# A change to a kernel

A Trainium2 kernel in Tile. Each change is traced through the code before it is run; then its result is given, and at the end why.

## The inputs

From the reference program:

~~~python
kernel_name = 'mk_gnn_resnorm_d2_gnn_r32_04fd47'
~~~

The reference program's inputs, by name, type and shape:

~~~text
x: float32 [3125, 128]
src: int32 [100000]
dst: int32 [100000]
edge_attr_16: float32 [100000, 16]
edge_type_4: int32 [100000]
L0_gnn_W: float32 [128, 128]
L0_gnn_b: float32 [128]
L1_gnn_rel_emb: float32 [4, 8]
L1_gnn_W_l: float32 [4, 128, 512]
L1_gnn_b_l: float32 [4, 512]
L1_gnn_W_r: float32 [4, 128, 512]
L1_gnn_b_r: float32 [4, 512]
L1_gnn_W_e: float32 [4, 24, 512]
L1_gnn_att: float32 [4, 4, 128]
L1_gnn_bias: float32 [4, 128]
L1_gnn_gate: float32 [4]
L1_gnn_g1: float32 [128]
L1_gnn_bt1: float32 [128]
L1_gnn_g2: float32 [128]
L1_gnn_bt2: float32 [128]
L1_gnn_Wf1: float32 [128, 256]
L1_gnn_bf1: float32 [256]
L1_gnn_Wf2: float32 [256, 128]
L1_gnn_bf2: float32 [128]
~~~

## The kernel

This version passes the check below. Parts that the changes do not touch are left out, as marked.

~~~python
from contextlib import ExitStack
import concourse.bass as bass
import concourse.tile as tile
from concourse import mybir
from concourse.bass import ds
from concourse.masks import make_identity
from concourse._compat import with_exitstack
F32 = mybir.dt.float32
I32 = mybir.dt.int32
U16 = mybir.dt.uint16
BF16 = mybir.dt.bfloat16
AF = mybir.ActivationFunctionType
OP = mybir.AluOpType
AX = mybir.AxisListType
ENG = mybir.EngineType
PSUM = bass.MemoryType.PSUM
DRAM = bass.MemoryType.DRAM
P = 128
# ... lines 19 to 21 left out
R = 4
H = 4
HC = H * F
# ... lines 25 to 33 left out
NT = (E + NK * (P - 1)) // P
NTC = -(-NT // P)
PW = 2 + DE
TW = HC + H
BIG = 1.0e30
# ... lines 39 to 43 left out
def general(ctx: ExitStack, tc: tile.TileContext, a, out):
# ... lines 45 to 47 left out
    dram = ctx.enter_context(tc.tile_pool(name="dram", bufs=1, space=DRAM))
# ... lines 49 to 54 left out
        return bass.AP(tensor=src.tensor, offset=src.offset, ap=[[0, parts], [1, n]])
# ... lines 56 to 69 left out
    with tc.tile_pool(name="srt", bufs=1) as srt, tc.tile_pool(name="srt2", bufs=3) as srt2, \
            tc.tile_pool(name="srtp", bufs=1, space=PSUM) as srtp:
# ... lines 72 to 100 left out
        nc.vector.scalar_tensor_tensor(key_b, blk, float(R), typ_i, op0=OP.mult, op1=OP.add)
# ... lines 102 to 196 left out
    edges = ctx.enter_context(tc.tile_pool(name="edges", bufs=1))
    sp = edges.tile([P, NT, PW], F32, name="sp")
    nc.sync.dma_start(sp, sorted_d.rearrange("(p t) w -> p t w", p=P))
    def src_of(t):
        return bass.IndirectOffsetOnAxis(ap=sp[:, t, 0:1].bitcast(I32), axis=0)
    h_all = edges.tile([NB, NBLK, F], F32, name="h_all")
    with tc.tile_pool(name="l0c", bufs=1) as l0c, tc.tile_pool(name="l0", bufs=4) as l0, \
            tc.tile_pool(name="l0p", bufs=4, space=PSUM) as l0p:
# ... lines 205 to 240 left out
    with tc.tile_pool(name="m0c", bufs=1) as m0c, tc.tile_pool(name="m0", bufs=3) as m0, \
            tc.tile_pool(name="m0p", bufs=2, space=PSUM) as m0p:
# ... lines 243 to 248 left out
        for b in range(NBLK):
# ... lines 250 to 255 left out
            lb = nc.values_load(last0_i[0:1, b:b + 1], engines=[ENG.SP], min_val=0, max_val=NT,
# ... lines 257 to 289 left out
    with tc.tile_pool(name="tbc", bufs=1) as tbc, tc.tile_pool(name="tb", bufs=2) as tb, \
            tc.tile_pool(name="tbp", bufs=2, space=PSUM) as tbp:
# ... lines 292 to 301 left out
        with nc.allow_non_contiguous_dma(reason="32 values"):
# ... lines 303 to 322 left out
        for b in range(NBLK):
# ... lines 324 to 327 left out
            row = tb.tile([NB, R, TW], F32, name="row")
# ... lines 329 to 336 left out
    with tc.tile_pool(name="at", bufs=3) as at, tc.tile_pool(name="atp", bufs=1, space=PSUM) as atp:
        T = {}
        accp = at.tile([NB, TW], F32, name="acc1", bufs=4)
# ... lines 340 to 384 left out
        def stage_d(t):
# ... lines 386 to 389 left out
            tm = at.tile([NB, H], F32, name="tm")
# ... lines 391 to 422 left out
            acc = at.tile([NB, TW], F32, name="acc1", bufs=4)
# ... lines 424 to 438 left out
    with tc.tile_pool(name="fc", bufs=1) as fc, tc.tile_pool(name="fw", bufs=1) as fw, \
            tc.tile_pool(name="fp", bufs=2, space=PSUM) as fp:
        def row(name, n, parts=NB):
# ... lines 442 to 468 left out
        with nc.allow_non_contiguous_dma(reason="256 values"):
# ... lines 470 to 558 left out
WA = 32
WQ = 64
TT = 784
TR = 112
TC = TT // TR
GT = 8
NGR = TT // GT
NQ = TT // 4
NP = 3200
NB2 = NP // P
NPW = NP + WQ
XW = HC + H
RW = 4 * P + 2
LO = -1.0e28
class Ordered:
    def __init__(self, tc, engine):
        self.tc, self.engine, self.last = tc, engine, None
    def __getattr__(self, name):
        f = getattr(self.engine, name)
        def issue(*args, **kw):
            ins = f(*args, **kw)
            if self.last is not None:
                self.tc.add_manual_dep(ins.ins, self.last,
                                       mybir.DependencyInfo(mybir.DependencyClass.NoSync, mybir.DependencyReason.DATA),
                                       reason="order of issue")
# ... lines 584 to 586 left out
def behind(b):
    return min(NQ, -(-int(TT * (P * (b + 1) / N) ** 0.5 + 6) // 4))
UD, ND, SHI = 52, 240, NB2
# ... lines 590 to 605 left out
def windows(ctx: ExitStack, tc: tile.TileContext, a, out, flag):
    nc = tc.nc
    cst = ctx.enter_context(tc.tile_pool(name="cst", bufs=1))
    dram = ctx.enter_context(tc.tile_pool(name="fdram", bufs=1, space=DRAM))
    S = {}
    seg_d = S["seg_d"] = dram.tile([TT, P], BF16, name="seg_d")
# ... lines 612 to 617 stand in the diff
    ident = cst.tile([P, P], F32, name="f_ident")
    loc_e = cst.tile([P, TT], BF16, name="loc_e")
    src_e = S["xli_e"] = cst.tile([P, TT], I32, name="src_e")
    typ_e = cst.tile([P, TT], BF16, name="typ_e")
    d0_i = S["d0_i"] = cst.tile([1, TT], I32, name="d0_i")
    tb = S["tb"] = cst.tile([16, 2 * TT + 1], BF16, name="tb")
    tk = S["tk"] = cst.tile([16, 2 * TT], BF16, name="tk")
    ns2 = S["ns2"] = cst.tile([16, 2 * TT], BF16, name="ns2")
    iw = cst.tile([P, P], F32, name="iw")
# ... lines 627 to 634 stand in the diff
    make_identity(nc, ident)
    nc.gpsimd.iota(iw, pattern=[[1, P]], base=0, channel_multiplier=0, allow_small_or_imprecise_dtypes=True)
    nc.gpsimd.iota(pid, pattern=[[0, 1]], base=0, channel_multiplier=1)
    nc.gpsimd.iota(ir, pattern=[[1, R]], base=0, channel_multiplier=0, allow_small_or_imprecise_dtypes=True)
    def bcast(src, n, parts):
        return bass.AP(tensor=src.tensor, offset=src.offset, ap=[[0, parts], [1, n]])
    def of_tile(t, col):
        return bass.IndirectOffsetOnAxis(ap=col[:, t:t + 1], axis=0)
# ... lines 643 to 646 left out
    def onehot8(pool, g, w, ve=nc.vector):
        o = pool.tile([P, GT, w], F32, name="oh")
        ve.tensor_tensor(o, loc_e[:, g * GT:(g + 1) * GT].unsqueeze(2).to_broadcast([P, GT, w]),
                         iw[:, :w].unsqueeze(1).to_broadcast([P, GT, w]), op=OP.is_equal)
        return o
    def ints(pool, name, op, v, op2=None, v2=None):
        t = pool.tile([P, 1], I32, name=name)
        nc.vector.tensor_scalar(t, pid, v, v2, op0=op, op1=op2) if op2 else \
            nc.vector.tensor_scalar(t, pid, v, None, op0=op)
        f = pool.tile([P, 1], F32, name=name + "f")
        nc.vector.tensor_copy(f, t)
# ... lines 658 to 663 stand in the diff
        dc_i = l0c.tile([1, UD], I32, name="dc_i")
        ic = l0c.tile([P, 12 * SHI], BF16, name="ic")
        il = l0c.tile([P, P], BF16, name="il")
        pool = Ordered(tc, nc.gpsimd)
        def gather(t):
            pool.indirect_dma_start(out=xg[:, t % XG, :F], out_offset=None, in_=a["x"], in_offset=of_tile(t, src_e))
        with tc.tile_pool(name="pr", bufs=1) as pr, tc.tile_pool(name="prp", bufs=2, space=PSUM) as prp:
# ... lines 671 to 698 left out
            thr = pr.tile([1, NQ], F32, name="thr")
            nc.vector.memset(thr, 0.0)
            for b in range(NB2):
                if behind(b) < NQ:
# ... lines 703 to 709 left out
            nc.vector.tensor_copy(il, iw)
# ... lines 711 to 726 left out
            for k, t1 in ((2, 4 * UP), (4, 4 * UQ)):
# ... lines 728 to 730 left out
                nc.vector.tensor_tensor(df, v0[:, :, 0:1].to_broadcast([TC, TR // k, k]), v0, op=OP.subtract)
# ... lines 732 to 734 left out
            rfl = pr.tile([16, 3, TT], F32, name="rfl")
            nc.sync.dma_start(rfl.rearrange("p i t -> p (i t)"),
                              bass.AP(tensor=fl_d.tensor, offset=fl_d.offset, ap=[[0, 16], [1, 3 * TT]]))
# ... lines 738 to 742 left out
            nc.vector.tensor_tensor(loc, dst, wt.unsqueeze(2).to_broadcast([TR, TC, P]), op=OP.subtract)
            to_e(loc_e, loc)
            lastt = E // P
            assert E - lastt * P == 32
            nc.vector.memset(loc_e[32:64, lastt:], -1.0)
            nc.vector.memset(loc_e[64:, lastt:], -1.0)
            nc.vector.memset(loc_e[:, lastt + 1:], -1.0)
            nc.vector.tensor_copy(d0_i, rB[0:1])
# ... lines 751 to 758 stand in the diff
            rm = pr.tile([TR, TC, RW], BF16, name="rm")
            b, k, f, l = (rm[:, :, o:o + P] for o in (0, P + 2, 2 * P + 2, 3 * P + 2))
            nc.vector.memset(k[:, :, 0:1], 0.0)
            nc.vector.tensor_tensor(k[:, :, 1:], dst[:, :, 1:], dst[:, :, :P - 1], op=OP.is_equal)
            nc.vector.tensor_scalar(b, k, 1.0, BIG, op0=OP.subtract, op1=OP.mult)
            nc.vector.memset(rm[:, :, P:P + 2], -BIG)
            nsr = pr.tile([TR, TC], F32, name="nsr")
            nc.vector.tensor_tensor(nsr, dst[:, :, 0], dst[:, :, P - 1], op=OP.not_equal)
            nc.vector.tensor_tensor(src, dst, dst[:, :, 0:1].to_broadcast([TR, TC, P]), op=OP.is_equal)
            nc.vector.tensor_tensor(f, src, nsr.unsqueeze(2).to_broadcast([TR, TC, P]), op=OP.mult)
            nc.vector.tensor_tensor(l, dst, dst[:, :, P - 1:].to_broadcast([TR, TC, P]), op=OP.is_equal)
# ... lines 770 to 772 left out
            sj = pr.tile([1, TT], F32, name="sj")
            def count(j, n):
                nc.vector.tensor_reduce(bad[0:1, j:j + 1], sj[:, :n], AX.X, OP.add)
            for j, (w, x, y) in enumerate((
                    (W, rF[0:1], rL[0:1]), (WQ - WW + 1, rF4[:, :, 0], rF4[:, :, 3]),
# ... lines 778 to 786 left out
            nc.vector.tensor_tensor(sj[:, :TT - 1], rF[0:1, 1:], rL[0:1, :TT - 1], op=OP.is_lt)
            count(5, TT - 1)
            nc.vector.tensor_tensor(sj[:, :NGR - 2], rF[0:1, 2 * GT::GT], rL[0:1, GT - 1:TT - 2 * GT:GT], op=OP.is_le)
            count(6, NGR - 2)
            nc.vector.tensor_tensor(sj[:, :NQ], rF4[:, :, 0], thr, op=OP.is_lt)
            count(7, NQ)
# ... lines 793 to 795 left out
            nc.vector.tensor_reduce(bs, bp, AX.X, OP.add)
            nc.vector.tensor_scalar(flag, bs, 0.0, None, op0=OP.is_gt)
            lk = pr.tile([16, TT, 2], F32, name="lk")
            nc.vector.memset(lk[:, 0, 0:1], 0.0)
            nc.vector.tensor_tensor(lk[:, 1:, 0], rF[:, 1:], rL[:, :TT - 1], op=OP.is_equal)
            nc.vector.tensor_tensor(lk[:, :, 1], rF, rL, op=OP.is_equal)
            lkf = lk.rearrange("p t i -> p (t i)")
            nc.vector.tensor_scalar(tb[:, :2 * TT], lkf, 1.0, BIG, op0=OP.subtract, op1=OP.mult)
            nc.vector.memset(tb[:, 2 * TT:], -BIG)
# ... lines 805 to 808 left out
        with tc.tile_pool(name="m0c", bufs=1) as m0c, tc.tile_pool(name="l0", bufs=2) as l0, \
                tc.tile_pool(name="l0e", bufs=1) as l0e, tc.tile_pool(name="m0", bufs=2) as m0, \
                tc.tile_pool(name="l0p", bufs=1, space=PSUM) as l0p, \
                tc.tile_pool(name="m0p", bufs=1, space=PSUM) as m0p:
            pe, ve, act, sp = (Ordered(tc, e) for e in (nc.tensor, nc.vector, nc.scalar, nc.sync))
            jobs = {}
            def at_step(s, eng, f):
                jobs.setdefault((s, eng), []).append(f)
# ... lines 817 to 819 left out
            arow = l0e.tile([R * H, F], F32, name="arow")
# ... lines 821 to 824 left out
            fb = wl.rearrange("p r w -> p (r w)")[:, :TT]
# ... lines 826 to 828 left out
            ones = l0e.tile([P, P], F32, name="fones")
            nc.vector.memset(ones, 1.0)
            p2 = l0e.tile([P, 2], F32, name="p2")
            p1_ = ints(l0e, "p1_", OP.logical_shift_right, 1)
            for i in range(2):
                nc.vector.tensor_scalar(p2[:, i:i + 1], p1_, float(i), None, op0=OP.is_equal)
# ... lines 835 to 840 stand in the diff
                        p0 = r * 2 * DE + i * DE
                        sp.dma_start(we[p0:p0 + DE], a["L1_gnn_W_e"][r, 0:DE, :])
                        sp.dma_start(attr[p0:p0 + DE], bcast(a["L1_gnn_att"][r], HC, DE))
                sp.dma_start(arow, a["L1_gnn_att"].rearrange("r h c -> (r h) c"))
            def load_table_weights():
                sp.dma_start(w0, a["L0_gnn_W"])
                sp.dma_start(b0, bcast(a["L0_gnn_b"], F, P))
                sp.dma_start(wl[:, :, :HC], a["L1_gnn_W_l"].rearrange("r f h -> f r h"))
                sp.dma_start(wr, a["L1_gnn_W_r"].rearrange("r f h -> f r h"))
                with nc.allow_non_contiguous_dma(reason="32 values"):
                    sp.dma_start(cr[0:DR, :], a["L1_gnn_rel_emb"].rearrange("r d -> d r"))
            def edge_weights():
                act.activation(weh, we, AF.Copy)
                ve.tensor_sub(wel, we, weh.bitcast(F32))
                ve.tensor_mul(attr, attr, we)
                v2 = l0e.tile([P, H], F32, name="v2")
                ve.tensor_reduce(v2, attr.rearrange("p (h c) -> p h c", h=H), AX.X, OP.add)
# ... lines 858 to 880 stand in the diff
                n = row.shape[-1]
                hi = m0.tile([1, 2, XW], F32R, name="xh", bufs=3)
                act.activation(hi[:, 0, :n], row, AF.Copy)
                ve.tensor_sub(hi[:, 1, :n], row, hi[:, 0, :n].bitcast(F32))
                for i in range(2):
                    sp.dma_start(cbl[p0 + i:p0 + i + 1, r, :n].bitcast(F32), hi[:, i, :n].bitcast(F32))
            def linear_weights(r):
                def f():
                    at_ = m0.tile([P, HC], F32, name="xf")
                    sp.dma_start(at_, bcast(a["L1_gnn_att"][r], HC, P))
                    row = m0.tile([1, XW], F32, name="xlr", bufs=3)
                    sp.dma_start(row[:, :HC], bcast(a["L1_gnn_b_l"][r], HC, 1))
                    for w in (wl[:, r], row):
# ... lines 894 to 896 left out
                        ve.tensor_reduce(w[:, HC:XW], tmp[:n].rearrange("p (h c) -> p h c", h=H), AX.X, OP.add)
                        ve.tensor_scalar(w[:, HC:XW], w[:, HC:XW], SLOPE, None, op0=OP.mult)
                    halves(r, 0, row)
                return f
            def constant(r):
                def f():
                    cw = m0.tile([P, HC], F32, name="xf")[:DR + 1]
                    sp.dma_start(cw[0:DR], a["L1_gnn_W_e"][r, DE:DE + DR, :])
                    sp.dma_start(cw[DR:DR + 1], bcast(a["L1_gnn_b_r"][r], HC, 1))
                    cp = bank().rearrange("p a b -> p (a b)")[0:1]
                    pe.matmul(cp, cr[:, r:r + 1], cw, start=True, stop=True)
                    halves(r, 2, cp)
                return f
            p5, p31 = ints(l0e, "p5", OP.logical_shift_right, 5), ints(l0e, "p31", OP.bitwise_and, 31)
            for i, f in enumerate([edge_weights] +
                                  [linear_weights(r) for r in range(R)] +
                                  [constant(r) for r in range(R)]):
                at_step(3 + i, "ve", f)
            ees, erows = {}, {}
            def load_chunk(c):
                rows = erows[c] = l0e.tile([TR, P * DE], F32, name="earow")
                v = a["edge_attr_16"].rearrange("e d -> (e d)")
                w = P * DE
                o = c * TR * w
                full = min(TR, (E * DE - o) // w)
                if full < TR:
                    ve.memset(rows, 0.0)
                sp.dma_start(rows[:full], v[o:o + full * w].rearrange("(p x) -> p x", x=w))
                if full < TR:
                    rest = E * DE - o - full * w
                    sp.dma_start(rows[full:full + 1, :rest],
                                 v[o + full * w:E * DE].rearrange("(q x) -> q x", q=1))
            def turn_chunk(c, k0):
                if k0 == 0:
                    ees[c] = l0.tile([P, TR, 2, DE], F32, name="ee")
# ... lines 932 to 935 left out
                hi = ee[:, :, 0, k0:k0 + 4]
                tv = tp.rearrange("p k t -> p t k")
                act.activation(hi.bitcast(F32R), tv, AF.Copy)
                ve.tensor_sub(ee[:, :, 1, k0:k0 + 4], tv, hi)
            QC = TR // 4
            NS = NQ - UD
            def turned_at(f):
                return f * (NS - 6) // (NQ // 4)
            def step_of(u):
                return turned_at(u // 4)
            load_chunk(0)
            sp.dma_start(fb, bcast(fl_d[2:3, :], TT, P))
            places()
            load_edge_weights()
            load_table_weights()
            for k0 in range(0, DE, 4):
                turn_chunk(0, k0)
            for c in range(1, TC):
                at_step(step_of(QC * (c - 1) + 3), "sp", lambda c=c: load_chunk(c))
                for k0 in range(0, DE, 4):
                    at_step(step_of(QC * c) - 6 + k0 // 4, "ve", lambda c=c, k0=k0: turn_chunk(c, k0))
            X = {}
            def onehot4(u):
                o = X["oh", u] = l0.tile([P, 4, WA], F32, name="oh", bufs=3)
                ve.tensor_tensor(o, loc_e[:, 4 * u:4 * u + 4].unsqueeze(2).to_broadcast([P, 4, WA]),
                                 iw[:, :WA].unsqueeze(1).to_broadcast([P, 4, WA]), op=OP.is_equal)
            def turned(us):
                mp = bank()
# ... lines 964 to 973 stand in the diff
            def sums0(u):
                o = X.pop(("oh", u))
                sg = l0p.tile([P, F + 1], F32, name="sg")
                for i in range(4):
                    t = 4 * u + i
                    pe.matmul(sg[i * WA:(i + 1) * WA], o[:, i], xg[:, t % XG], start=True, stop=True)
                    if t + XG < TT:
                        gather(t + XG)
                X["sg", u] = sg
            def out_copy(u):
                g = X["sgs", u] = l0.tile([P, F + 1], F32, name="sgs")
                act.activation(g, X.pop(("sg", u)), AF.Copy)
            def spread0(u):
                q = X["ohq", u] = l0.tile([P, WQ], F32, name="ohq")
                ve.tensor_scalar(q, iw[:, :WQ], rv[:, u:u + 1], None, op0=OP.is_equal)
            def out0(u):
                g, q = X.pop(("sgs", u)), X.pop(("ohq", u))
                fo = X["fo", u] = l0p.tile([P, 2, WQ], F32, name="fo")
                pe.matmul(fo[:, 0], g[:, :F], q, start=True, stop=True)
                pe.matmul(fo[:, 1], g[:, F:].to_broadcast([P, P]), q, start=True, stop=True)
            def add0(u):
                n = node(4 * u, ENG.DVE)
                ve.tensor_tensor(acc0[:, :, ds(n, WQ)], acc0[:, :, ds(n, WQ)], X.pop(("fo", u)), op=OP.add)
            A = l0e.tile([P, SHI, ND + 12], F32, name="A")
            lo_f = l0e.tile([P, TD], F32, name="lo_f")
            c_f = l0e.tile([P, TD], F32, name="c_f")
            tmp_i = l0e.tile([P, TD], I32, name="tmp_i")
# ... lines 1001 to 1010 left out
            def count(u):
                w = counted(u)
                cn = l0p.tile([P, SHI, w], F32, name="dn")
                for i in range(4):
                    t = 4 * u + i
                    ol = l0.tile([P, P], BF16, name="ol", bufs=4)
                    ve.tensor_scalar(ol, il, lo_f[:, t:t + 1], None, op0=OP.is_equal)
                    oc = l0.tile([P, SHI * w], BF16, name="oc", bufs=4)
                    ve.tensor_scalar(oc, ic[:, :SHI * w], c_f[:, t:t + 1], None, op0=OP.is_equal)
                    pe.matmul(cn.rearrange("p a b -> p (a b)"), ol, oc, start=(i == 0), stop=(i == 3))
                X["cn", u] = cn
            def count_add(u):
                n = nc.values_load(dc_i[0:1, u:u + 1], engines=[ENG.DVE], min_val=0, max_val=ND - 1,
                                   skip_runtime_bounds_check_because="a node's number, bounded")
                v = A[:, :, ds(n, counted(u))]
                ve.tensor_tensor(v, v, X.pop(("cn", u)), op=OP.add)
# ... lines 1027 to 1033 left out
            def counted_sums(k):
                if k == 0:
                    X["dn"] = l0p.tile([P, 2, ND], F32, name="dn")
                pe.matmul(X["dn"][:, 0], X.pop(("xc", k)), A[:, k, :ND], start=(k == 0), stop=False,
                          skip_group_check=True)
                if k == SHI - 2:
                    X["as"] = l0e.tile([P, ND], F32, name="as")
# ... lines 1041 to 1057 left out
            def block(b, s):
# ... lines 1059 to 1066 left out
                def mean():
                    mw = m0p.tile([P, F + 1], F32, name="mw")
# ... lines 1069 to 1093 left out
                    htp = m0p.tile([P, F], F32, name="mw")
                    pe.transpose(htp, d["y0"], ident)
                    act.activation(new("ht", [P, F], 2), htp, AF.Copy)
                def tables():
                    xa = m0p.tile([P, R, H], F32, name="mw")
                    pe.matmul(xa, two[:, 0], cbl[:, :, HC:], start=True, stop=False)
                    pe.matmul(xa, d["ht"], wl[:, :, HC:], start=False, stop=True)
                    for r in range(R):
                        xp, xq = (m0p.tile([P, HC], F32, name="xp", bufs=3) for _ in range(2))
# ... lines 1103 to 1105 left out
                        xl = d["xl", r] = m0.tile([P, XW], F32, name="xlr", bufs=3)
                        xh = d["xh", r] = m0.tile([P, 2, HC], F32R, name="xh", bufs=3)
                        act.activation(xh[:, 0], xq, AF.Copy)
                        act.activation(xl[:, :HC], xp, AF.Copy)
                        act.activation(xl[:, HC:], xa[:, r], AF.Copy)
                        d["xq", r] = xq
                def half(r):
                    xh = d["xh", r]
                    sp.dma_start(xl_v[b][:, r], d["xl", r])
                    ve.tensor_sub(xh[:, 1], d["xq", r], xh[:, 0].bitcast(F32))
                    sp.dma_start(xr_v[b][:, r], xh.bitcast(F32).rearrange("p s w -> p (s w)"))
                at_step(s, "ve", take)
                at_step(s + 1, "ve", mean)
                at_step(s + 2, "act", lambda: act.activation(d["ng"], d["ng"], AF.Exp))
                at_step(s + 3, "ve", stats)
                at_step(s + 4, "act", lambda: act.activation(d["mv"][:, 1:2], d["mv"][:, 1:2], AF.Sqrt))
                at_step(s + 5, "ve", scaled)
                at_step(s + 6, "ve", turn)
                at_step(s + 7, "burst", tables)
                for r in range(R):
                    at_step(s + 8, "half", lambda r=r: half(r))
            for b in range(NB2):
                block(b, max(behind(b) - UD, C2 + 4 * b if b * P < ND else 0) + 1)
            at_step(NS, "ve", rows_of_sources)
            for f in range(NQ // 4):
                at_step(turned_at(f), "edges", range(4 * f, 4 * f + 4))
            last = max(s for s, _ in jobs)
            onehot4(UD)
            for s in range(last + 1):
                u = UD + s
                for f in jobs.pop((s, "sp"), []):
                    f()
                if UD < u <= NQ:
                    out_copy(u - 1)
                edges = jobs.pop((s, "edges"), [])
                for us in edges:
                    turned(us)
                halves_ = jobs.pop((s, "half"), [])
                if halves_:
                    halves_.pop(0)()
                if u + 1 < NQ:
                    onehot4(u + 1)
                if halves_:
                    halves_.pop(0)()
                if u < NQ:
                    spread0(u)
                for f in halves_:
# ... lines 1153 to 1158 stand in the diff
                    if i == 0 and UD < u <= NQ:
                        add0(u - 1)
# ... lines 1161 to 1166 stand in the diff
                if u < NQ:
                    sums0(u)
                for f in jobs.pop((s, "burst"), []):
                    f()
                for us in edges:
                    keep(us)
    acc1 = ctx.enter_context(tc.tile_pool(name="ac1", bufs=1)).tile([P, NPW], F32, name="acc1")
    nc.vector.memset(acc1, 0.0)
    with tc.tile_pool(name="ac", bufs=1) as ac, tc.tile_pool(name="at", bufs=2) as at, \
            tc.tile_pool(name="atp", bufs=1, space=PSUM) as atp:
# ... lines 1177 to 1188 left out
        nc.vector.scalar_tensor_tensor(pqh, pq, float(H), ph, op0=OP.mult, op1=OP.add)
        def sel(name, n, f):
            t = ac.tile([P, n], F32, name=name)
            nc.vector.tensor_scalar(t, iw[:, :n], f, None, op0=OP.is_equal)
            return t
        hrsel, qm, rsum, rsel = sel("hrsel", 16, p16), sel("qm", GT, pq), sel("rsum", 32, pqh), sel("rsel", R, p4)
        tps = atp.tile([16, P], F32, name="row", bufs=2)
# ... lines 1196 to 1201 left out
        nc.vector.tensor_reduce(gs[:, 0:1], gw, AX.X, OP.max)
        nc.vector.tensor_scalar(gw, gw, gs[:, 0:1], None, op0=OP.subtract)
        nc.scalar.activation(gw, gw, AF.Exp)
        nc.vector.tensor_reduce(gs[:, 1:2], gw, AX.X, OP.add)
# ... lines 1206 to 1210 left out
        nc.vector.tensor_reduce(gwr, gj, AX.X, OP.add)
        nc.vector.tensor_scalar(gwr, gwr, 1.0 / H, None, op0=OP.mult)
        RG, EG = 3, 2 * GT
        m2 = ac.tile([16, (RG + 1) * EG], F32, name="m2")
        d2 = ac.tile([16, (RG + 1) * EG], F32, name="d2")
        tb, tk, ns2 = S["tb"], S["tk"], S["ns2"]
        mc = at.tile([16, 1], F32, name="mc", bufs=3)
        nc.vector.memset(mc, -BIG)
# ... lines 1219 to 1238 stand in the diff
                rv_ = S["rm_d"][u * 4:u * 4 + 8, :]
                for i in range(4):
                    sp.dma_start(g["rm"][i * 32:(i + 1) * 32],
                                 bass.AP(tensor=rv_.tensor, offset=rv_.offset + i * RW,
                                         ap=[[4 * RW, 2], [0, 16], [1, RW]]))
            d["w"] = []
            for i, k in windows_of(u):
# ... lines 1246 to 1248 left out
                sp.dma_start(w[:n * 2 * R].bitcast(F32), xr_n[ds(n4, n)].rearrange("n k c -> (n k) c"))
                d["w"].append((w, slice(i * P, (i + k) * P), n * 2 * R))
        def load(u):
            d = Q[u]
            d["xl"] = at.tile([P, 4, XW], F32, name="xl", bufs=10)
            for i in range(4):
                pool.indirect_dma_start(out=d["xl"][:, i], out_offset=None, in_=xl_d,
                                        in_offset=of_tile(u * 4 + i, S["xli_e"]))
        def onehots(u):
            d = Q[u]
            d["oh"] = at.tile([P, 512], F32R, name="oht", bufs=2)
            ve.tensor_scalar(d["oh"], d["sg"], p64, None, op0=OP.is_equal)
        def distance(u):
            d = Q[u]
            d["far"] = at.tile([P, 512], BF16, name="far", bufs=1)
            act.activation(d["far"], d["sg"], AF.Abs, bias=pm)
        def masked(u):
            d = Q[u]
            d["ea"] = at.tile([P, 512], F32R, name="ea", bufs=2)
            ve.scalar_tensor_tensor(d["ea"], d["far"], 16.0, d["er"], op0=OP.is_lt, op1=OP.mult)
        def linear(u):
            d, g = Q[u], G[u // 2]
# ... lines 1271 to 1278 stand in the diff
            pe.matmul(z, weh[:, hs[h]], d["ea"], start=True, stop=False)
            pe.matmul(z, wel[:, hs[h]], d["ea"], start=False, stop=False)
            for w, c, n in d["w"]:
                pe.matmul(z[:, c], w[:n, hs[h]], d["oh"][:n, c], start=False, stop=False)
            for i in range(4):
                pe.matmul(z[:, es[i]], d["xl"][:, i, hs[h]], ident, is_transpose=True,
                                 start=False, stop=(i == 3))
            d["z", h] = z
        def relu(u, h):
            d = Q[u]
            d["r", h] = at.tile([P, 512], F32, name="relu", bufs=5)
# ... lines 1290 to 1305 stand in the diff
                             start=False, stop=True, skip_group_check=True)
        def masks(d):
            return d["rm"][:, 0:P], d["rm"][:, 1:P + 1], d["rm"][:, P + 2:2 * P + 2]
        def local1(g):
            d = G[g]
            b, bn, k = masks(d)
            m = at.tile([P, P], F32, name="m", bufs=1)
            ve.tensor_tensor_scan(m, b, d["row"], -BIG, op0=OP.add, op1=OP.max)
            d["y"] = at.tile([P, P], F32, name="y", bufs=1)
            ve.tensor_tensor_scan(d["y"][:, ::-1], bn[:, ::-1], m[:, ::-1], -BIG, op0=OP.add, op1=OP.max)
            d["e"] = at.tile([P, P], F32, name="e", bufs=1)
            ve.scalar_tensor_tensor(d["e"], d["y"], LO, d["row"], op0=OP.max, op1=OP.subtract)
            d["v"] = at.tile([P, 4], F32, name="v")
            ve.tensor_scalar_max(d["v"][:, 0:2], d["y"][:, 0:P:P - 1], LO)
        def local_exp(g):
            d = G[g]
            d["p"] = at.tile([P, P], F32, name="p", bufs=1)
            act.activation(d["p"], d["e"], AF.Exp, scale=-1.0)
        def local2(g):
            d = G[g]
# ... lines 1326 to 1333 left out
            ve.tensor_tensor(d["x"], v.unsqueeze(1).to_broadcast([P, GT, 4]),
                             qm.unsqueeze(2).to_broadcast([P, GT, 4]), op=OP.mult)
        def alphas(g):
            d = G[g]
# ... lines 1338 to 1342 left out
        def ends_p(g):
            d = G[g]
            d["xp"] = atp.tile([16, GT, 4], F32, name="sm_p")
            pe.matmul(d["xp"], hrsel, d["x"], start=True, stop=True)
        def ends(g):
            xp = G[g]["xp"]
# ... lines 1349 to 1354 left out
        def joint(g):
            c0, n = g * 2 * GT, min(WJ, 2 * TT - g * 2 * GT)
            k0 = g % RG * EG
            return n, slice(k0, k0 + n), tb[:, c0:c0 + n], tb[:, c0 + 1:c0 + n + 1], tk[:, c0:c0 + n]
        def joined1(g):
            d = G[g]
# ... lines 1361 to 1371 left out
        def joined2(g):
            d = G[g]
# ... lines 1374 to 1393 left out
        def joined3_p(g):
            d = G[g]
            d["rp"] = atp.tile([P, GT, 2], F32, name="sm_p")
            pe.matmul(d["rp"], hrT, d["rho"], start=True, stop=True)
        def joined3(g):
            d = G[g]
            rp = d["rp"]
            rq = at.tile([P, GT, 2], F32, name="rq")
            ve.tensor_tensor(rq, rp, qm.unsqueeze(2).to_broadcast([P, GT, 2]), op=OP.mult)
            r2 = at.tile([P, 2], F32, name="r2")
            ve.tensor_reduce(r2, rq.rearrange("p q i -> p i q"), AX.X, OP.add)
# ... lines 1405 to 1408 left out
        def joined4_p(g):
            d = G[g]
            d["wp"] = atp.tile([P, GT, H], F32, name="sm_p")
            pe.matmul(d["wp"], d["f"], rsum, start=True, stop=True)
        def joined4(g):
            d = G[g]
            wp = d["wp"]
            oh = onehot8(at, g, WA, ve)
            d["wo"] = at.tile([P, GT, H, WA], F32, name="wo")
            ve.tensor_tensor(d["wo"], wp.unsqueeze(3).to_broadcast([P, GT, H, WA]),
                                    oh.unsqueeze(2).to_broadcast([P, GT, H, WA]), op=OP.mult)
        def sums(u):
            d, g = Q[u], G[u // 2]
            ag = atp.tile([P, F], F32, name="ag")
            for h in range(H):
                for i in range(4):
                    pe.matmul(ag[cg[i], :], g["wo"][:, (u % 2) * 4 + i, h], d["xl"][:, i, hs[h]],
                                     start=(h == 0), stop=(h == H - 1))
# ... lines 1427 to 1446 stand in the diff
                f(i // every)
        LATE = 8
        def zr(u, h):
# ... lines 1450 to 1457 stand in the diff
            part(joined4, s, 8, 2, NGR)
            part(alphas, s, 4, 2, NGR)
            part(onehots, s, 0, 1, NQ)
            zr(u, 0)
            zr(u, 1)
            for h in (2, 3):
                if 0 <= u - 1 < NQ:
                    score(u - 1, h)
            part(score_end, s, 3, 2, NGR)
            part(ends_p, s, 4, 2, NGR)
            part(joined3_p, s, 7, 2, NGR)
            part(ends, s, 4, 2, NGR)
            part(joined1, s, 6, 2, NGR)
            part(local1, s, 3, 2, NGR)
            part(joined3, s, 7, 2, NGR)
            part(masked, s, 0, 1, NQ)
            part(spread, s, LATE, 1, NQ)
            part(sums, s, LATE, 1, NQ)
            zr(u, 2)
            part(joined_exp, s, 6, 2, NGR)
            part(local_exp, s, 3, 2, NGR)
            part(sums_out, s, LATE, 1, NQ)
            zr(u, 3)
            part(joined2, s, 6, 2, NGR)
            part(local2, s, 3, 2, NGR)
            part(linear, s, 1, 1, NQ)
            part(add_sums_p, s, LATE, 1, NQ)
# ... lines 1485 to 1491 stand in the diff
            tc.tile_pool(name="fp", bufs=2, space=PSUM) as fp:
        def row(name, n):
            t = fc.tile([P, n], F32, name="f_" + name)
            nc.scalar.dma_start(t, bcast(a["L1_gnn_" + name], n, P))
# ... lines 1496 to 1498 left out
        gw = row("gate", R)
        gm = fc.tile([P, 2], F32, name="fgm")
        nc.vector.tensor_reduce(gm[:, 0:1], gw, AX.X, OP.max)
        nc.vector.tensor_scalar(gw, gw, gm[:, 0:1], None, op0=OP.subtract)
        nc.scalar.activation(gw, gw, AF.Exp)
        nc.vector.tensor_reduce(gm[:, 1:2], gw, AX.X, OP.add)
        nc.vector.reciprocal(gm[:, 1:2], gm[:, 1:2])
        nc.vector.tensor_scalar(gw, gw, gm[:, 1:2], None, op0=OP.mult)
        bias = row("bias", R * F)
# ... lines 1508 to 1512 left out
        g1, bt1, g2, bt2, bf2 = (row(x, F) for x in ("g1", "bt1", "g2", "bt2", "bf2"))
# ... lines 1514 to 1518 left out
        with nc.allow_non_contiguous_dma(reason="256 values"):
# ... lines 1520 to 1532 left out
        for b in range(NB2):
            tp = fp.tile([P, F], F32, name="hm")
            nc.tensor.transpose(tp, acc1[:, b * P:(b + 1) * P], ident)
# ... lines 1536 to 1541 left out
        for b in range(NB2):
            x = r1[:, b]
            nc.vector.tensor_scalar(x, x, mv1[:, b, 0:1], rs1[:, b:b + 1], op0=OP.subtract, op1=OP.mult)
# ... lines 1545 to 1601 left out
~~~

## The check

Each version is built for the chip and then run in the instruction-level simulator with its race detector on. The run must end, and the outputs must be finite and agree with the reference within bounds. A version can fail by a data race, a semaphore race, a deadlock, NaN or inf, wrong values, a read of memory that it has not written, or a refusal by the build. The simulator fills memory that was never written with NaN and refuses most reads of bytes that still belong to an earlier tile. Tile gives a tile its slot at its first write; tiles of one tag take their slots in the order in which the code first writes them, while other ready work may be reordered; a deadlock over slots is found when the kernel is built. The race detector takes semaphore waits and drains, with what follows from them, as order. Queue order serves between TensorE's matmuls and transposes, except in the row-tile case below; on another engine it does not order a compute instruction's write after an earlier compute instruction's read, whatever the distance. It also counts as data races, when nothing orders them, two engines on one PSUM bank and 32-partition quadrant, reads included; two matmuls from different row tiles of one tiling mode into one bank and quadrant; and two Pool instructions in which different Q7 cores both read or both write the same 16 partitions, the cores being counted from each operand's start partition. A wait on an engine's compute instruction covers its earlier compute instructions. Most reads of SBUF or PSUM bytes last written under another tensor's name are refused, padding included.

## Change 1, to the kernel above

~~~diff
--- before.py
+++ after.py
@@ -612,6 +612,8 @@
     rm_d = S["rm_d"] = dram.tile([TT, RW], BF16, name="rm_d")
     fl_d = dram.tile([3, TT], F32, name="fl_d")
     eat_d = dram.tile([NQ, 2 * DE, 512], F32, name="eat_d")
+    lb_d = dram.tile([NQ // 4, P, 16 * H * R], F32, name="lb_d")
+    v2_d = dram.tile([P, H], F32, name="v2_d")
     xl_d = dram.tile([NP * R, XW], F32, name="xl_d")
     xr_d = dram.tile([NP * R * 2, HC], F32, name="xr_d")
     h_d = dram.tile([NB2, P, F], F32, name="fh_d")
@@ -627,8 +629,6 @@
     pid = cst.tile([P, 1], I32, name="pid")
     ir = cst.tile([P, R], F32, name="ir")
     attw = cst.tile([P, H, 2, WA], F32, name="attw")
-    vw = cst.tile([P, 2, WA], F32, name="vw")
-    tm = tng = cst.tile([P, TT, R], BF16, name="tmr")
     rv = cst.tile([P, NQ], F32, name="rv")
     weh = cst.tile([P, HC], F32R, name="weh")
     wel = cst.tile([P, HC], F32R, name="wel")
@@ -658,6 +658,7 @@
         return f
     with tc.tile_pool(name="l0c", bufs=1) as l0c:
         acc0 = l0c.tile([P, 2, NPW], F32, name="acc0")
+        tng = l0c.tile([P, TT, R], BF16, name="tng")
         XG, TD = 24, 4 * UD
         xg = l0c.tile([P, XG, F + 1], F32, name="xg")
         nc.vector.memset(xg[:, :, F:], 1.0)
@@ -751,8 +752,9 @@
             nc.vector.tensor_scalar_min(dc_i, rF4[:, :UD, 0], float(ND - 1))
             typ = floats("typ", typi)
             to_e(typ_e, typ)
-            nc.vector.tensor_tensor(tm, typ_e.unsqueeze(2).to_broadcast([P, TT, R]),
+            nc.vector.tensor_tensor(tng, typ_e.unsqueeze(2).to_broadcast([P, TT, R]),
                                     ir.unsqueeze(1).to_broadcast([P, TT, R]), op=OP.is_equal)
+            nc.vector.tensor_scalar(tng, tng, 1.0, BIG, op0=OP.subtract, op1=OP.mult)
             seg = pr.tile([TR, TC, P], BF16, name="seg")
             nc.vector.scalar_tensor_tensor(seg, typ, 32.0, loc, op0=OP.mult, op1=OP.add)
             nc.sync.dma_start(seg_d.rearrange("(c p) e -> p c e", p=TR), seg)
@@ -835,6 +837,8 @@
                 nc.vector.tensor_scalar(two[:, i], ones, p2[:, i:i + 1], None, op0=OP.mult)
             cr = l0e.tile([DR + 1, R], F32, name="cr")
             nc.vector.memset(cr, 1.0)
+            vt = l0e.tile([P, 4, H, R], F32, name="vt")
+            i4 = l0e.tile([P, 4], F32, name="i4")
             def load_edge_weights():
                 for i in range(2):
                     for r in range(R):
@@ -858,23 +862,25 @@
                 ve.tensor_scalar(v2, v2, SLOPE, None, op0=OP.mult)
                 atp_ = bank()[:, 0, :R * H]
                 pe.transpose(atp_, arow, ident[:R * H, :R * H])
+                sp.dma_start(v2_d, v2)
+                vd = l0e.tile([P, R, H], F32, name="vd")
+                with nc.allow_non_contiguous_dma(reason="2048 values"):
+                    for t in range(4):
+                        sp.dma_start(vd[32 * t:32 * t + 32], v2_d.rearrange("(r x) h -> x r h", r=R))
+                for t in range(4):
+                    ve.tensor_scalar(vt[:, t].rearrange("p h r -> p r h"), vd, i4[:, t:t + 1], None, op0=OP.mult)
                 ve.memset(attw, 0.0)
-                ve.memset(vw, 0.0)
                 for i in range(2):
-                    ve.tensor_copy(vw[:, i, 16 * i:16 * i + 16].rearrange("p (h r) -> p h r", r=R),
-                                   v2.unsqueeze(2).to_broadcast([P, H, R]))
                     for h in range(H):
                         ve.tensor_scalar(attw[:, h, i, 16 * i + 4 * h:16 * i + 4 * h + 4],
                                          atp_.rearrange("p (r h) -> p h r", r=R)[:, h], 1.0 - SLOPE, None, op0=OP.mult)
             def places():
                 fbv = fb.rearrange("p (u i) -> p u i", i=4)
-                i4 = l0e.tile([P, 4], F32, name="i4")
                 ve.tensor_scalar(i4, iw[:, :4], p5, None, op0=OP.is_equal)
                 ve.tensor_scalar(rv, fbv[:, :, 0], -1.0, p31, op0=OP.mult, op1=OP.add)
                 for i in range(4):
                     ve.scalar_tensor_tensor(rv, fbv[:, :, i], i4[:, i:i + 1], rv, op0=OP.mult, op1=OP.add)
             def rows_of_sources():
-                ve.tensor_scalar(tng, tm, 1.0, BIG, op0=OP.subtract, op1=OP.mult)
                 ve.tensor_scalar_min(typ_e, typ_e, float(R - 1))
                 ve.scalar_tensor_tensor(src_e, src_e, R, typ_e, op0=OP.mult, op1=OP.add)
             def halves(r, p0, row):
@@ -964,10 +970,21 @@
                 for j, u in enumerate(us):
                     c, i0 = u // QC, u * 4 % TR
                     pe.transpose(mp[:, j], ees[c][:, i0:i0 + 4].rearrange("p t s d -> p (t s d)"), ident)
-                em = l0.tile([P, 4, P], F32R, name="emt", bufs=3)
+                em = l0.tile([P, 4, P], F32R, name="emt", bufs=2)
                 act.activation(em, mp, AF.Copy)
                 X["emt", us[0]] = em
+            def lin(us):
+                em = X["emt", us[0]].bitcast(F32)
+                ln = X["ln"] = m0p.tile([P, 4, 4, H * R], F32, name="mw")
+                for j in range(4):
+                    pe.matmul(ln[:, j], em[:, j], vt, start=True, stop=True)
+            def lin_add(us):
+                lb = X["lb"] = l0.tile([P, 16, H, R], F32, name="lb")
+                t = 4 * us[0]
+                ve.tensor_tensor(lb, X.pop("ln").rearrange("p j t (h r) -> p (j t) h r", r=R),
+                                 tng[:, t:t + 16].unsqueeze(2).to_broadcast([P, 16, H, R]), op=OP.add)
             def keep(us):
+                sp.dma_start(lb_d[us[0] // 4], X.pop("lb").rearrange("p t h r -> p (t h r)"))
                 em = X.pop(("emt", us[0])).bitcast(F32)
                 for j, u in enumerate(us):
                     sp.dma_start(eat_d[u].rearrange("x (t e) -> t x e", t=4), em[:, j])
@@ -1153,6 +1170,8 @@
                     f()
                 if UD < u <= NQ:
                     out0(u - 1)
+                for us in edges:
+                    lin(us)
                 counts = jobs.pop((s, "count"), [])
                 for i, v in enumerate(counts):
                     count(v)
@@ -1161,6 +1180,8 @@
                     count_add(v)
                 if UD < u <= NQ and not counts:
                     add0(u - 1)
+                for us in edges:
+                    lin_add(us)
                 for e in ("act", "ve"):
                     for f in jobs.pop((s, e), []):
                         f()
@@ -1219,20 +1240,25 @@
         dc = at.tile([16, 1], F32, name="dc", bufs=3)
         nc.vector.memset(dc, 0.0)
         carry = {"m": mc, "d": dc}
-        Q, G = {}, {}
+        Q, G, LB = {}, {}, {}
         pe, ve, act, pool, sp = (Ordered(tc, e) for e in (nc.tensor, nc.vector, nc.scalar, nc.gpsimd, nc.sync))
         es = [slice(i * P, (i + 1) * P) for i in range(4)]
         cg = [slice(i * WA, (i + 1) * WA) for i in range(4)]
         hs = [slice(h * F, (h + 1) * F) for h in range(H)]
+        def load_codes(u):
+            d = Q[u] = {}
+            d["sg"] = at.tile([P, 512], BF16, name="sg", bufs=4)
+            sv = S["seg_d"][u * 4:u * 4 + 4, :]
+            sp.dma_start(d["sg"], bass.AP(tensor=sv.tensor, offset=sv.offset, ap=[[0, P], [1, 512]]))
+            if u % 4 == 0:
+                LB[u // 4] = at.tile([P, 4, 4, H, R], F32, name="lb")
+                sp.dma_start(LB[u // 4].rearrange("p j t h r -> p (j t h r)"), lb_d[u // 4])
         def load_rows(u):
-            d = Q[u] = {}
+            d = Q[u]
             d["er"] = at.tile([P, 512], F32, name="er", bufs=2)
             ev = eat_d[u]
             sp.dma_start(d["er"], bass.AP(tensor=ev.tensor, offset=ev.offset,
                                           ap=[[0, R], [512, 2 * DE], [1, 512]]))
-            d["sg"] = at.tile([P, 512], BF16, name="sg", bufs=3)
-            sv = S["seg_d"][u * 4:u * 4 + 4, :]
-            sp.dma_start(d["sg"], bass.AP(tensor=sv.tensor, offset=sv.offset, ap=[[0, P], [1, 512]]))
             if u % 2 == 0:
                 g = G[u // 2] = {}
                 g["rm"] = at.tile([P, RW], BF16, name="rm", bufs=5)
@@ -1271,8 +1297,7 @@
             if u % 2 == 0:
                 g["lx"] = at.tile([P, 4, 2, H, R], F32, name="lx")
             ve.tensor_tensor(g["lx"][:, :, u % 2],
-                             tng[:, u * 4:u * 4 + 4].unsqueeze(2).to_broadcast([P, 4, H, R]),
-                             d["xl"][:, :, HC:].unsqueeze(3).to_broadcast([P, 4, H, R]), op=OP.add)
+                             LB[u // 4][:, u % 4], d["xl"][:, :, HC:].unsqueeze(3).to_broadcast([P, 4, H, R]), op=OP.add)
         def z_of(u, h):
             d = Q[u]
             z = atp.tile([P, 512], F32, name="z", bufs=3)
@@ -1290,16 +1315,12 @@
             act.activation(d["r", h], d["z", h], AF.Relu)
         def score(u, h):
             d, g = Q[u], G[u // 2]
+            first = u % 2 == 0 and h == 0
+            if first:
+                g["row"] = atp.tile([P, P], F32, name="row", bufs=2)
             for i in range(4):
                 pe.matmul(g["row"][cg[i], :], attw[:, h, u % 2], d["r", h][:, es[i]],
-                                 start=False, stop=False, skip_group_check=True)
-        def score_edges(u):
-            d, g = Q[u], G[u // 2]
-            if u % 2 == 0:
-                g["row"] = atp.tile([P, P], F32, name="row", bufs=2)
-            for i in range(4):
-                pe.matmul(g["row"][cg[i], :], vw[:, u % 2], d["ea"].bitcast(F32)[:, es[i]],
-                                 start=(u % 2 == 0), stop=False, skip_group_check=True)
+                                 start=first, stop=False, skip_group_check=True)
         def score_end(g):
             d = G[g]
             pe.matmul(d["row"], d["lx"].rearrange("p i u h r -> p (i u h r)"), ident, is_transpose=True,
@@ -1427,20 +1448,20 @@
             d["ag"] = ag
         def spread(u):
             d = Q[u]
-            d["ohq"] = at.tile([P, P], F32, name="ohq")
-            ve.tensor_scalar(d["ohq"], iw, rv[:, u:u + 1], None, op0=OP.is_equal)
+            d["ohq"] = at.tile([P, WQ], F32, name="ohq")
+            ve.tensor_scalar(d["ohq"], iw[:, :WQ], rv[:, u:u + 1], None, op0=OP.is_equal)
         def sums_out(u):
             d = Q[u]
             d["ags"] = at.tile([P, F], F32, name="ags")
             act.activation(d["ags"], d["ag"], AF.Copy)
         def add_sums_p(u):
             d = Q[u]
-            d["fo"] = atp.tile([P, P], F32, name="fo")
+            d["fo"] = atp.tile([P, WQ], F32, name="fo")
             pe.matmul(d["fo"], d["ags"], d["ohq"], start=True, stop=True)
         def add_sums(u):
             fo = Q.pop(u)["fo"]
             n = node(u * 4, ENG.DVE)
-            ve.tensor_tensor(acc1[:, ds(n, WQ)], acc1[:, ds(n, WQ)], fo[:, :WQ], op=OP.add)
+            ve.tensor_tensor(acc1[:, ds(n, WQ)], acc1[:, ds(n, WQ)], fo, op=OP.add)
         def part(f, s, lag, every, n):
             i = s - lag
             if i >= 0 and i % every == 0 and i // every < n:
@@ -1450,8 +1471,9 @@
             if 0 <= u < NQ:
                 z_of(u, h)
                 relu(u, h)
-        for s in range(-1, NQ + LATE + 2):
+        for s in range(-2, NQ + LATE + 2):
             u = s - 1
+            part(load_codes, s, -2, 1, NQ)
             part(load_rows, s, -1, 1, NQ)
             part(load, s, 0, 1, NQ)
             part(distance, s, 0, 1, NQ)
@@ -1485,7 +1507,6 @@
             part(add_sums, s, LATE, 1, NQ)
             part(joined4_p, s, 7, 2, NGR)
             if 0 <= u < NQ:
-                score_edges(u)
                 score(u, 0)
                 score(u, 1)
     with tc.tile_pool(name="fc", bufs=1) as fc, tc.tile_pool(name="fw", bufs=3) as fw, \
~~~

### Trace

1. The diff, hunk by hunk.
- `lb_d` [49, 128, 256] and `v2_d` [128, 4] are added in DRAM.
- `vw` and the `tm`/`tng` tile leave `cst`. `tng` [P, TT, R] BF16 moves into `l0c`, and the mask becomes 0 or -BIG in the preparation.
- `vt` [P,4,H,R] and `i4` [P,4] are allocated in `l0e` before `load_edge_weights`.
- `edge_weights` sends `v2` through `v2_d` into `vd` and fills `vt`. `places` keeps only the writing of `i4`.
- `emt` goes from 3 to 2 buffers. `lin` adds a PSUM tile under tag `mw`, `lin_add` adds SBUF `lb`, and `keep` stores `lb_d`.
- The step loop calls `lin(us)` after `out0` and `lin_add(us)` after `add0`.
- Second phase: `load_codes` at lag -2, tile `lb` under `LB`, `linear` reading `LB`, `score_edges` removed with `start=first` moved into `score`, and `ohq`/`fo` narrowed to WQ.

2. Mask. `tng` is written by `is_equal`, then in place by `1.0, BIG, subtract, mult`, giving 0 or -BIG. Its only printed reader is `lin_add`, inside the `l0c` scope. The later `linear` no longer reads it, so moving it out of `cst` leaves no printed reader behind. The old late computation in `rows_of_sources` read `tm`, which the preparation had filled from `typ_e` by the same `is_equal`, so the early one has the same input.

3. Contents of `vt`. `we` rows are `p0 = r*32 + i*16`, so `v2` row `32r + x` holds relation r, with x = (s, d). `vd[32t + x, r, h]` reads `v2_d` as "(r x) h -> x r h", which is that row. `vt[:, t]` is `vd` times `i4[:, t]`, where `i4` is `p5 == t` and `p5` is partition >> 5, so only partitions 32t..32t+31 survive. `em[:, j]` has partitions (t s d) and one column per edge, so `matmul(ln[:, j], em[:, j], vt)` gives, per edge, 64 values (t, h, r). The algebra is right once `vt` is filled.

4. Operands of `lin`. The output is [128, 4, 16] against a moving operand of 64 elements per partition. `d["wp"]` [P, GT, H] against `rsum` [P, 32] is already such a split, so the counts agree. `ln` is 256 fp32, 1 KiB, within one 2 KiB bank. The four matmuls have `start=True, stop=True` on disjoint columns. The Trainium skill states in its PSUM page that the first matmul's flag clears bits over the bank and not data, so finished groups keep their values.

5. When is `vt` first written, and when is `lin` first called? The writer is `ve.tensor_scalar(vt[:, t]...)` inside `edge_weights`. That function is only queued: `for i, f in enumerate([edge_weights] + ...)` with `at_step(3 + i, "ve", f)`, so it goes to step 3. No direct call appears; the direct calls before the loop are `load_chunk(0)`, `places()`, `load_edge_weights()`, `load_table_weights()` and `turn_chunk(0, k0)`. `load_edge_weights` writes `we`, `attr` and `arow`, not `vt`.

6. The reader. `at_step(turned_at(f), "edges", range(4*f, 4*f+4))`, with `turned_at(f) = f*(NS-6)//(NQ//4)`. NQ = 784/4 = 196, NS = 196 - 52 = 144, NQ//4 = 49. Then turned_at(0) = 0, turned_at(1) = 138//49 = 2, turned_at(2) = 276//49 = 5, and turned_at(48) = 135.

7. The loop by hand. At s = 0, `edges = jobs.pop((0, "edges"), [])` is [range(0, 4)]. `turned` writes `em`. `for us in edges: lin(us)` then issues four matmuls with `vt` as moving operand. The "ve" jobs come later in the same trip, and (3, "ve") is popped only when s = 3. At s = 2 the second group, u = 4..7, does the same. At s = 3 `edge_weights` writes `vt` for the first time, and from s = 5 on it is filled before use.

8. Could something else fill `vt` before step 0? It is allocated bare after `nc.vector.memset(cr, 1.0)`, and that memset covers `cr` only. `i4` is written in `places()`, called before the loop, so it is not the gap. Could the scheduler move the write ahead of the read? The write comes later in the code, so at the matmul no writer exists to depend on, and a later write is ordered after the read. Before the change this did not matter: `turned` and `keep` used only `ident` and `em`, while `vw` and `attw` served the second phase. The first `lin` therefore reads a tile with no writer, and this happens on every schedule.

9. Remaining places. `mw` with one slot: `lin` and `lin_add` fall in one step, with counts and `add0` between them. The printed jobs using the tag (`mean`, `turn`, `tables`) come after `lin_add`, so no printed cycle forms; the middle of `mean` is left out. `emt` with two buffers: each is written and stored within a step.

10. Second phase. `load_codes(0)` runs at s = -2 and creates `Q[0]`; `load_rows(0)` at s = -1 finds it. `LB` k is loaded at s = 4k-2 and last read by `linear(4k+3)` at s = 4k+4; `LB` k+2 comes at s = 4k+6, so two buffers suffice. `sg` is loaded at u-2 and last printed in use at s = u, within four buffers. `score` sets `start` for even u, h = 0 on all four `cg[i]`, one per quadrant, and the rest accumulate. For `fo`, columns up to WQ were the only ones read before.

11. Weighing. The arithmetic, slots and flags hold on the printed lines. The fault met first, and certain, is the matmul of `lin` at steps 0 and 2 reading `vt`, which is not written before step 3. Were it let through, NaN would spread into `lb_d` for the first eight u, but the read itself comes earlier. The forecast is a read of memory that was never written.

Verdict before the run: it reads memory that it has not written, or goes out of bounds (chance of passing: 4 in 100).

### Result

The version read memory that it had not written, or went out of bounds.

~~~text
RuntimeError: Attempt to read data for sbuf tensor vt_397 (id: 63) accessed memory that's uninitialized
~~~

## Trying a fix

Step 7 of the trace found this fault: `vt_397` in the message is the tile `vt`, which `lin` reads at steps 0 and 2 before `edge_weights` runs at step 3. The repair must issue `edge_weights` before the step loop, after `places` and its loads.

~~~diff
--- before.py
+++ after.py
@@ -915,8 +915,7 @@
                 return f
             p5, p31 = ints(l0e, "p5", OP.logical_shift_right, 5), ints(l0e, "p31", OP.bitwise_and, 31)
-            for i, f in enumerate([edge_weights] +
-                                  [linear_weights(r) for r in range(R)] +
+            for i, f in enumerate([linear_weights(r) for r in range(R)] +
                                   [constant(r) for r in range(R)]):
-                at_step(3 + i, "ve", f)
+                at_step(4 + i, "ve", f)
             ees, erows = {}, {}
             def load_chunk(c):
@@ -955,4 +954,5 @@
             load_edge_weights()
             load_table_weights()
+            edge_weights()
             for k0 in range(0, DE, 4):
                 turn_chunk(0, k0)
~~~

The direct call writes all of `vt` before the first `lin`, with `i4`, `we`, `attr` and `arow` already issued; the other weight jobs keep steps 4 to 11. No tile is added. The PSUM tile from `bank()` is used up inside the call, so a slot cycle is unlikely. The remaining risk is a fault in the left-out lines or in the second phase, which the failed run may not have reached. Chance of passing: 84 in 100.

The patched version passed the check.

The run confirms that the direct call of `edge_weights` serves both early groups and that nothing else fails the check; it was not run on a chip. The patch cures the fault and gives up only the queued place of `edge_weights` at step 3. "The repair must issue `edge_weights` before the step loop" is too strong: a job under "sp" at step 0 is popped before `lin`, and moving the first two groups past step 3 would also put the write before the read. That `bank()` adds no slot cycle rested on left-out lines.

## Why change 1 failed

The deciding rule, that most reads of bytes never written are refused, this matmul's read of `vt` among them, comes from the check and its message. The order that the code issues is what counts, because a write issued later gives an earlier read nothing to wait for. Before the change `turned` and `keep` read nothing that `edge_weights` fills, and its results were first used in the second phase. A chip would be harmed too: by the code, stale SBUF bytes would enter `lb_d` for u = 0 to 7 (not run).

The trace in hindsight. Steps 5 to 8 decided it, and a recount of their numbers agrees.

One statement in step 1 is false: "`places` keeps only the writing of `i4`". `places` also still writes `rv`, first from `fbv[:, :, 0]` and then in the loop over `i`. Nothing later rests on it. The list of direct calls in step 5 is incomplete: `block(b, ...)` and `onehot4(UD)` are also called before the loop, but no printed line of either writes `vt`. Step 8 says that `turned` and `keep` used only `ident` and `em`; `turned` also reads `ees`, which does not touch the verdict.

The passing run settles, for the simulator, the claims of steps 9 and 10 on the slots of `mw`, `emt`, `LB` and `sg`, since the patched version leaves those lines and the steps of the `lin` calls alone. Step 9 on `mw` rested partly on left-out lines of `mean`.

To carry over. When a change makes a job in a step-scheduled loop read a tile that another queued job fills, compute the first step of both and their order within a step, because the writer's place in the source text does not set when it is issued.
